# A change to a kernel

A Trainium2 kernel in Tile for eight cores. Each change is traced through the code before it is run; then its result is given, and at the end why.

## The inputs

From the reference program:

~~~python
kernel_name = 'mk_conv_preact_d2_conv_nchw32_a29c12'
~~~

The reference program's inputs, by name, type and shape, before any split over the cores:

~~~text
x: bfloat16 [16, 32, 256, 256]
L0_conv_w_c1: bfloat16 [8, 32]
L0_conv_w_c2: bfloat16 [128, 8]
L0_conv_weight1: bfloat16 [4, 32, 32, 3, 3]
L0_conv_weight2: bfloat16 [4, 32, 32, 3, 3]
L0_conv_weight3: bfloat16 [4, 32, 32, 3, 3]
L1_conv_weight: bfloat16 [32, 32, 64, 64]
L1_conv_bias: bfloat16 [32, 1, 1]
~~~

## The kernel

This version passes the check below.

~~~python
import numpy as np
from concourse import mybir, bass
from concourse.bass import RemoteDMATransfer, Dst
from concourse.libnrt import PhysicalAddress, get_dma_mask_from_physical, logical_to_physical_core_id
from concourse.kernels.custom_comms.mesh import tile_mesh_alltoall_device
BF = mybir.dt.bfloat16
F32 = mybir.dt.float32
ALU = mybir.AluOpType
ACTF = mybir.ActivationFunctionType
AX = mybir.AxisListType
GROUPS = [list(range(8))]
WP = 260
NI = 2
def input_shard_spec():
    return {"x": (("core_a", "core_b", "hbm"), None, None, None)}
def _tables():
    t = {}
    cm = np.arange(128) % 32
    p2 = np.arange(128) % 32
    t["a1"] = np.concatenate(
        [(p2[:, None] // 2 == cm[None, :] // 2) / 8.0, (p2[:, None] == np.arange(32)[None, :]) / 4.0], 1)
    t["rw"] = np.arange(128)[:, None] == 32 + np.arange(64)[None, :]
    t["id128"] = np.eye(128)
    t["i4"] = (p2[:, None] == np.arange(32)[None, :]) * 1.0
    t["m4"] = (np.arange(128)[:, None] // 32 == np.arange(4)[None, :]) * 1.0
    k = np.arange(64)
    kh = (k // 8) * 8 + (k % 2) * 4 + (k % 8) // 2 + 96
    kw = np.arange(64) + 96
    h = np.arange(256)
    ah = 2 * np.pi * ((h[:, None] * kh[None, :]) % 256) / 256
    bw = 2 * np.pi * ((h[:, None] * kw[None, :]) % 256) / 256
    f1 = np.concatenate([np.cos(ah), np.sin(ah)], 1)
    t["f1"] = f1.reshape(128, 2, 128).reshape(128, 256)
    f2c = np.concatenate([np.cos(bw), np.sin(bw)], 1)
    f2s = np.concatenate([-np.sin(bw), np.cos(bw)], 1)
    f2 = np.stack([f2c, f2s], 1).reshape(2, 128, 2, 128)
    t["f2"] = f2.transpose(1, 0, 2, 3).reshape(128, 512)
    cb = np.stack([np.cos(bw) + np.sin(bw), np.cos(bw) - np.sin(bw)], 0)
    t["cb"] = cb.transpose(2, 0, 1).reshape(64, 512)
    g = np.stack([np.cos(ah), np.sin(ah)], 0).reshape(2, 128, 2, 64)
    t["gm"] = g.transpose(0, 3, 2, 1).reshape(128, 256)
    return {n: np.ascontiguousarray(a, dtype=np.float32) for n, a in t.items()}
def kernel(tc, ins, outs):
    nc = tc.nc
    x, out = ins["x"], outs[0]
    w5 = ins["L1_conv_weight"]
    V, S, G, T = nc.vector, nc.scalar, nc.gpsimd, nc.tensor
    pid = nc.sync.partition_id()
    with tc.tile_pool(name="dram", bufs=1, space=bass.MemoryType.DRAM) as dp, \
         tc.tile_pool(name="sb", bufs=1) as sp, \
         tc.tile_pool(name="psc", bufs=3, space=bass.MemoryType.PSUM) as psc, \
         tc.tile_pool(name="psl", bufs=2, space=bass.MemoryType.PSUM) as psl:
        def conv_ps():
            return psc.tile([128, 4, 256], F32, name="cps", tag="cps")
        turn = [0]
        def l1_ps(i=0):
            turn[0] += 1
            if i and turn[0] % 2:
                return conv_ps()[:, 0:2, :].rearrange("p a b -> p (a b)")
            return psl.tile([128, 512], F32, name="lps", tag="lps")[:]
        raws = {}
        def load_rows(i, j, n):
            h = j // 32
            if j % 32 == 0:
                raws[i, h] = sp.tile([128, 32, WP], BF, name="raw", tag=f"big{i}{h}")
            v = x[i].rearrange("c (m g) w -> g c m w", g=4)
            for g in range(4):
                nc.sync.dma_start(out=raws[i, h][32 * g:32 * g + 32, j % 32:j % 32 + n, 2:258], in_=v[g, :, j:j + n, :])
        for j, n in ((0, 16), (16, 16), (32, 16), (48, 8), (56, 8)):
            load_rows(0, j, n)
        dum = sp.tile([128, 2], F32, name="dum")
        V.memset(dum[:], 1.0)
        S.activation(dum[:, 1:2], dum[:, 0:1], ACTF.Sqrt)
        tab = {n: nc.inline_tensor(a, name="tab_" + n) for n, a in _tables().items()}
        def const(n, dt, shape):
            t = sp.tile(shape, dt, name="c_" + n)
            G.dma_start(t[:], tab[n][:])
            return t
        wnat = []
        for ci, nm in enumerate(("L0_conv_weight1", "L0_conv_weight2", "L0_conv_weight3")):
            t = sp.tile([128, 288], BF, name=f"wnat{ci}")
            nc.sync.dma_start(out=t[:], in_=ins[nm].rearrange("e o c a b -> (e o) (c a b)"))
            wnat.append(t)
        biasb = sp.tile([128, 1], BF, name="biasb")
        for g in range(4):
            nc.sync.dma_start(out=biasb[32 * g:32 * g + 32, :], in_=ins["L1_conv_bias"].rearrange("o a b -> o (a b)"))
        a1 = const("a1", F32, [128, 160])
        wc1b = sp.tile([32, 8], BF, name="wc1b")
        G.dma_start(out=wc1b[:], in_=ins["L0_conv_w_c1"].rearrange("k c -> c k"))
        wc2b = sp.tile([8, 4, 32], BF, name="wc2b")
        wc2v = ins["L0_conv_w_c2"].rearrange("(o e) k -> k e o", e=4)
        for e in range(4):
            G.dma_start(out=wc2b[:, e, :], in_=wc2v[:, e, :])
        m4 = const("m4", F32, [128, 4])
        i4 = const("i4", BF, [128, 32])
        Z = sp.tile([128, 260], BF, name="Z")
        V.memset(Z[:], 0.0)
        Z4 = Z[:, 0:256].unsqueeze(1).to_broadcast([128, 4, 256])
        RX = 20
        def ring(n, r):
            t = sp.tile([128, r, WP], BF, name=n)
            if n != "xB":
                G.memset(t[:, :, 0:2], 0.0)
                G.memset(t[:, :, 258:260], 0.0)
            return t
        xB, g1, d1, g2, d2 = ring("xB", RX), ring("g1", 12), ring("d1", 12), ring("g2", 8), ring("d2", 12)
        Wc = [sp.tile([128, 3, 3, 2, 32], BF, name=f"Wc{i}") for i in range(NI)]
        for i in range(NI):
            G.memset(Wc[i][:], 0.0)
        rw = const("rw", BF, [128, 64])
        f1 = const("f1", BF, [128, 256])
        f2 = const("f2", BF, [128, 512])
        id128 = const("id128", BF, [128, 128])
        cb = const("cb", BF, [64, 512])
        gm = const("gm", BF, [128, 256])
        ND = (20, 24)
        bnst = [sp.tile([128, ND[i], 6], F32, name=f"bnst{i}") for i in range(NI)]
        acc = [sp.tile([128, 2, 8], F32, name=f"acc{i}") for i in range(NI)]
        for i in range(NI):
            V.memset(acc[i][:], 0.0)
        def bn(i, col, t, o):
            V.bn_stats(bnst[i][:, col, :], t[:, o:o + 2, 2:258])
        def sums(i, col, t, o, n):
            j1 = sp.tile([128, n, 256], BF, name="junk", tag="recv1")
            S.activation(j1[:], t[:, o:o + n, 2:258], ACTF.Copy, accum_out=acc[i][:, 0, col:col + 1])
            S.activation(j1[:], t[:, o:o + n, 2:258], ACTF.Square, accum_out=acc[i][:, 1, col:col + 1])
        gns, cbias = [], []
        def rsqrt(a):
            V.tensor_scalar(a, a, 1e-5, None, ALU.add)
            S.activation(a, a, ACTF.Sqrt)
            S.activation(dum[:, 1:2], dum[:, 0:1], ACTF.Exp)
            V.reciprocal(a, a)
        def warm(n):
            for _ in range(n):
                pj = conv_ps()
                T.matmul(pj[:, 0:2, :], id128[:], raws[0, 0][:, 0:2, 2:258], start=True, stop=True)
        def weights(i, alone=False):
            mv = sp.tile([128, 2], F32, name=f"mv{i}")
            V.bn_aggr(mv[:], bnst[i][:])
            s2 = sp.tile([128, 2], F32, name=f"s2_{i}")
            sa = sp.tile([128, 2], F32, name=f"sa_{i}")
            V.reduce_sum(sa[:], acc[i][:], axis=AX.X)
            V.tensor_tensor(s2[:, 1:2], mv[:, 0:1], mv[:, 0:1], ALU.mult)
            V.tensor_tensor(s2[:, 1:2], s2[:, 1:2], mv[:, 1:2], ALU.add)
            V.tensor_copy(s2[:, 0:1], mv[:, 0:1])
            V.tensor_scalar(s2[:], s2[:], ND[i] / 32.0, None, ALU.mult)
            V.scalar_tensor_tensor(s2[:], sa[:], 1.0 / 16384.0, s2[:], ALU.mult, ALU.add)
            yield
            ps = l1_ps()
            T.matmul(ps[:, 0:2], a1[:, 0:128], s2[:], start=True, stop=True)
            T.matmul(ps[0:32, 2:3], a1[:, 128:160], s2[:, 0:1], start=True, stop=True)
            yield
            gs = sp.tile([128, 2], F32, name=f"gs{i}")
            V.tensor_copy(gs[:], ps[:, 0:2])
            gn = sp.tile([128, 2], F32, name=f"gn{i}")
            gap = sp.tile([32, 1], F32, name=f"gap{i}")
            V.tensor_copy(gn[:, 0:1], gs[:, 0:1])
            V.tensor_tensor(gn[:, 1:2], gs[:, 0:1], gs[:, 0:1], ALU.mult)
            V.tensor_tensor(gn[:, 1:2], gs[:, 1:2], gn[:, 1:2], ALU.subtract)
            rsqrt(gn[:, 1:2])
            V.tensor_scalar(gap[:], ps[0:32, 2:3], gn[0:32, 0:1], gn[0:32, 1:2], ALU.subtract, ALU.mult)
            gns.append(gn)
            yield
            ps2 = l1_ps()
            T.matmul(ps2[0:8, 0:1], wc1[:], gap[:], start=True, stop=True)
            yield
            hT = sp.tile([8, 1], F32, name=f"hT{i}")
            V.tensor_scalar(hT[:], ps2[0:8, 0:1], 0.0, None, ALU.max)
            yield
            ps3 = l1_ps()
            for g in range(4):
                for e in range(4):
                    T.matmul(ps3[32 * g:32 * g + 32, e:e + 1], wc2[:, e], hT[:], start=True, stop=True)
            yield
            if alone:
                warm(5)
            mx = sp.tile([128, 1], F32, name=f"mx{i}")
            V.reduce_max(mx[:], ps3[:, 0:4], axis=AX.X)
            lg = sp.tile([128, 4], F32, name=f"lg{i}")
            V.tensor_scalar(lg[:], ps3[:, 0:4], mx[:], None, ALU.subtract)
            ex = sp.tile([128, 4], F32, name=f"ex{i}")
            sm = sp.tile([128, 1], F32, name=f"sm{i}")
            S.activation(ex[:], lg[:], ACTF.Exp, scale=1.0 / 30.0)
            if alone:
                edge_xb(i, 0)
                zv = Z[:, 0:2 * RX].rearrange("p (j w) -> p j w", w=2)
                V.tensor_scalar(xB[:, :, 0:2], zv, gn[:, 0:1], None, ALU.add)
                V.tensor_scalar(xB[:, :, 258:260], zv, gn[:, 0:1], None, ALU.add)
            for h in range(2):
                zv = Z[:, 0:64].rearrange("p (j w) -> p j w", w=2)
                V.tensor_scalar(raws[i, h][:, :, 0:2], zv, gn[:, 0:1], None, ALU.add)
                V.tensor_scalar(raws[i, h][:, :, 258:260], zv, gn[:, 0:1], None, ALU.add)
            V.reduce_sum(sm[:], ex[:], axis=AX.X)
            V.reciprocal(sm[:], sm[:])
            V.tensor_tensor(ex[:], ex[:], m4[:], ALU.mult)
            cf = sp.tile([128, 1], F32, name=f"cf{i}")
            V.reduce_sum(cf[:], ex[:], axis=AX.X)
            V.tensor_tensor(cf[:], cf[:], sm[:], ALU.mult)
            D = sp.tile([128, 32], BF, name=f"D{i}")
            V.tensor_scalar(D[:], i4[:], cf[:], None, ALU.mult)
            mb = sp.tile([128, 2], BF, name=f"mb{i}")
            V.tensor_copy(mb[:, 0:1], gn[:, 0:1])
            V.tensor_tensor(mb[:, 1:2], gn[:, 0:1], mb[:, 0:1], ALU.subtract)
            yield
            yield
            pw = conv_ps()
            for ci in range(3):
                wv = wnat[ci][:].rearrange("p (c k) -> p c k", k=9)
                for r in range(2):
                    for ky in range(3):
                        g = ky + r
                        for kx in range(3):
                            o = (kx * 2 + r) * 32
                            T.matmul(pw[32 * g:32 * g + 32, ci, o:o + 32], wv[:, :, ky * 3 + kx], D[:],
                                     start=True, stop=True)
            if alone:
                warm(3)
            pv = pw[:, 0:3, 0:192].rearrange("p i (k r o) -> p i k r o", k=3, r=2)
            for pr, r in ((slice(0, 96), 0), (slice(32, 64), 1), (slice(64, 128), 1)):
                V.tensor_scalar(Wc[i][pr, 0, :, r, :], pv[pr, 0, :, r, :], gn[pr, 1:2], None, ALU.mult)
            for ci in (1, 2):
                for pr, r in ((slice(0, 96), 0), (slice(32, 64), 1), (slice(64, 128), 1)):
                    S.copy(Wc[i][pr, ci, :, r, :], pv[pr, ci, :, r, :])
            yield
            yield
            pb = l1_ps()
            for half in range(2):
                for dx in range(3):
                    T.matmul(pb[64 * half:64 * half + 64, 0:2], Wc[i][:, 0, dx].rearrange("p r o -> p (r o)"), mb[:],
                             start=(dx == 0), stop=(dx == 2))
            yield
            cbi = sp.tile([128, 1], F32, name=f"cbi{i}")
            V.reduce_sum(cbi[:], pb[:, 0:2], axis=AX.X)
            V.tensor_scalar(cbi[:], cbi[:], -1.0, None, ALU.mult)
            cbias.append(cbi)
        def first_stats():
            col = 0
            for k, (j, nd, na) in enumerate(((0, 5, 6), (16, 5, 6), (32, 5, 6), (48, 3, 2), (56, 2, 4))):
                t, o = raws[0, j // 32], j % 32
                for n in range(nd):
                    bn(0, col, t, o + 2 * n)
                    col += 1
                sums(0, k, t, o + 2 * nd, na)
        bias = sp.tile([128, 1], F32, name="bias")
        nbias = sp.tile([128, 1], F32, name="nbias")
        wc1 = sp.tile([32, 8], F32, name="wc1")
        wc2 = sp.tile([8, 4, 32], F32, name="wc2")
        W2 = sp.tile([128, 4, 64, 64], BF, name="W2")
        G.memset(W2[:], 0.0)
        def build_w2(hf):
            wn = sp.tile([128, 2, 32, 64], BF, name="wn", tag="av")
            for s2 in range(2):
                for s in (2 * hf, 2 * hf + 1):
                    nc.sync.dma_start(out=wn[32 * s2:32 * s2 + 32, s % 2],
                                      in_=w5[:, :, bass.ds(pid * 8 + (4 * s2 + s), 1), :].rearrange("c o x y -> c o (x y)"))
                    if s2 or s:
                        row = 64 - pid * 8 - (4 * s2 + s)
                    else:
                        row = ((8 - pid) % 8) * 8
                    nc.sync.dma_start(out=wn[64 + 32 * s2:96 + 32 * s2, s % 2],
                                      in_=w5[:, :, bass.ds(row, 1), :].rearrange("c o x y -> c o (x y)"))
            for s2 in range(2):
                for s in (2 * hf, 2 * hf + 1):
                    G.tensor_copy(W2[32 * s2:32 * s2 + 32, s, :, 32 * s2:32 * s2 + 32],
                                  wn[32 * s2:32 * s2 + 32, s % 2].rearrange("c o y -> c y o"))
                    pr = slice(64 + 32 * s2, 96 + 32 * s2)
                    sv = wn[pr, s % 2].rearrange("c o y -> c y o")
                    G.tensor_copy(W2[pr, s, 0:1, 32 * s2:32 * s2 + 32], sv[:, 0:1, :])
                    G.tensor_copy(W2[pr, s, 1:64, 32 * s2:32 * s2 + 32], sv[:, 63:0:-1, :])
        def segs(j0, j1, *mods):
            j = j0
            while j < j1:
                n = min([j1 - j] + [m - (j + off) % m for off, m in mods])
                yield j, n
                j += n
        def load_xb(u):
            vb = x[0][:, 2:254, :].rearrange("c (m g) w -> g c m w", g=4)
            o = 4 * u % RX
            lo, hi = max(4 * u, 1), min(4 * u + 4, 64)
            if hi > lo:
                for g in range(4):
                    nc.sync.dma_start(out=xB[32 * g:32 * g + 32, o + lo - 4 * u:o + hi - 4 * u, 2:258],
                                      in_=vb[g, :, lo - 1:hi - 1, :])
            for g in range(2):
                if u == 0:
                    nc.sync.dma_start(out=xB[64 + 32 * g:96 + 32 * g, 0, 2:258], in_=x[0, :, g, :])
                if u == 16:
                    nc.sync.dma_start(out=xB[32 * g:32 * g + 32, o, 2:258], in_=x[0, :, 254 + g, :])
        def edge_xb(i, u):
            mean = gns[i][:, 0:1]
            if u == 0:
                V.tensor_scalar(xB[0:64, 0, :], Z[0:64, :], mean[0:64], None, ALU.add)
            if u == 16:
                V.tensor_scalar(xB[64:128, 64 % RX, :], Z[64:128, :], mean[64:128], None, ALU.add)
        def make_xb(i, u):
            lo, hi = max(4 * u, 1), min(4 * u + 4, 65)
            for j, n in segs(lo, hi, (-1, 32), (0, RX)):
                S.copy(xB[0:64, j % RX:j % RX + n, :], raws[i, (j - 1) // 32][64:128, (j - 1) % 32:(j - 1) % 32 + n, :])
            lo, hi = 4 * u, min(4 * u + 4, 64)
            if hi > lo:
                o = lo % RX
                V.tensor_copy(xB[64:128, o:o + hi - lo, :], raws[i, lo // 32][0:64, lo % 32:lo % 32 + hi - lo, :])
            edge_xb(i, u)
        places = []
        def piece():
            places[0]()
        def mms(i, ci, u, A, B, bmax, res=None):
            ps = conv_ps()
            for b in range(2):
                j0 = 4 * u + 2 * b
                if j0 > 64:
                    break
                if b:
                    piece()
                hi = min(j0 + 2, 65)
                ha, hb = A(max(j0, 1), hi), B(j0, min(hi, bmax + 1))
                for k in range(max(len(ha), len(hb))):
                    for dx in range(3):
                        w = Wc[i][:, ci, dx].rearrange("p r o -> p (r o)")
                        for half, hs in ((0, ha), (1, hb)):
                            if k < len(hs):
                                j, n, t, o = hs[k]
                                T.matmul(ps[64 * half:64 * half + 64, j - 4 * u:j - 4 * u + n, :], w,
                                         t[:, o:o + n, 1 + dx:257 + dx], start=(dx == 0), stop=(dx == 2 and not res))
                    if res:
                        for half, hs in ((0, ha), (1, hb)):
                            if k < len(hs):
                                j, n, t, o = hs[k]
                                t, o = res[half](j)
                                T.matmul(ps[64 * half:64 * half + 64, j - 4 * u:j - 4 * u + n, :], rw[:],
                                         t[:, o:o + n, 2:258], start=False, stop=True)
            return ps
        def src_ring(t, r, *mods):
            return lambda a, b: [(j, n, t, j % r) for j, n in segs(a, b, (0, r), *mods)]
        def src_raw(i):
            return lambda a, b: [(j, n, raws[i, (j - 1) // 32], (j - 1) % 32) for j, n in segs(a, b, (-1, 32))]
        def conv1(i, u):
            ps = mms(i, 0, u, src_raw(i), src_ring(xB, RX), 64)
            cbi = cbias[i]
            def ev(pr, j, n):
                S.activation(g1[pr, j % 12:j % 12 + n, 2:258], ps[pr, j - 4 * u:j - 4 * u + n, :], ACTF.Identity,
                             bias=cbi[pr, :])
            if u == 0:
                ev(slice(0, 128), 1, 3)
                ev(slice(96, 128), 0, 1)
                V.memset(g1[64:96, 0, 2:258], 0.0)
            elif u < 16:
                ev(slice(0, 128), 4 * u, 4)
            else:
                ev(slice(0, 96), 64, 1)
                V.memset(g1[96:128, 64 % 12, 2:258], 0.0)
            if u < 16:
                o = 4 * u % 12
                V.tensor_copy(d1[0:64, o:o + 4, :], g1[64:128, o:o + 4, :])
            for j, n in segs(max(4 * u, 1), min(4 * u + 4, 65), (0, 12), (-1, 12)):
                V.tensor_copy(d1[64:128, (j - 1) % 12:(j - 1) % 12 + n, :], g1[0:64, j % 12:j % 12 + n, :])
        def conv2(i, u):
            ps = mms(i, 1, u, src_ring(g1, 12), src_ring(d1, 12), 63)
            if u == 0:
                S.copy(g2[:, 1:4, 2:258], ps[:, 1:4, :])
                S.copy(g2[64:128, 0, 2:258], ps[64:128, 0, :])
                V.memset(g2[0:64, 0, 2:258], 0.0)
            elif u < 16:
                o = 4 * u % 8
                S.copy(g2[:, o:o + 4, 2:258], ps[:])
            else:
                S.copy(g2[0:64, 0, 2:258], ps[0:64, 0, :])
                V.memset(g2[64:128, 0, 2:258], 0.0)
            for j, n in segs(max(4 * u, 1), min(4 * u + 4, 65), (0, 8), (0, 12)):
                V.tensor_copy(d2[64:128, j % 12:j % 12 + n, :], g2[0:64, j % 8:j % 8 + n, :])
            if u < 16:
                for j, n in segs(4 * u, 4 * u + 4, (0, 8), (1, 12)):
                    V.tensor_copy(d2[0:64, (j + 1) % 12:(j + 1) % 12 + n, :], g2[64:128, j % 8:j % 8 + n, :])
        x1d = [dp.tile([32, 65, 4, 256], BF, name=f"x1d{i}", addr_space="Local") for i in range(NI)]
        st2 = [sp.tile([128, 2, 18], F32, name=f"st2_{i}") for i in range(NI)]
        for i in range(NI):
            G.memset(st2[i][:], 0.0)
        late = []
        def squares():
            while late:
                i, pr, s, t, col = late.pop(0)
                jk = sp.tile([128, 4, 256], BF, name="jk", tag="jk")
                S.activation(jk[pr, s, :], t, ACTF.Square, bias=nbias[pr, :], accum_out=st2[i][pr, 1, col:col + 1])
        def conv3(i, u, xr):
            ps = mms(i, 2, u, src_ring(d2, 12, (-1, 32)), src_ring(g2, 8, (0, RX)), 64,
                     (lambda j: (raws[i, (j - 1) // 32], (j - 1) % 32), lambda j: (xB, j % RX)))
            if not i and u + 5 < 17:
                load_xb(u + 5)
            dv = x1d[i][:].rearrange("c j g w -> g c j w")
            o = 4 * (u % 2)
            def add(pr, s, col):
                t = xr[pr, s.start + o:s.stop + o, :]
                V.scalar_tensor_tensor(t, ps[pr, s, :], bias[pr, :], Z4[pr, s, :], ALU.add, ALU.add,
                                       accum_out=st2[i][pr, 0, col:col + 1])
                late.append((i, pr, s, t, col))
            if u == 0:
                add(slice(0, 128), slice(1, 4), 0)
                add(slice(96, 128), slice(0, 1), 17)
            elif u < 16:
                add(slice(0, 128), slice(0, 4), u)
            else:
                add(slice(0, 96), slice(0, 1), 16)
            if u == 1:
                for g in range(4):
                    nc.sync.dma_start(out=dv[g, :, 1:8, :], in_=xr[32 * g:32 * g + 32, 1:8, :])
                nc.sync.dma_start(out=dv[3, :, 0, :], in_=xr[96:128, 0, :])
            elif u == 16:
                for g in range(3):
                    nc.sync.dma_start(out=dv[g, :, 64, :], in_=xr[32 * g:32 * g + 32, 0, :])
            elif u % 2 == 1:
                v = u // 2
                for g in range(4):
                    nc.sync.dma_start(out=dv[g, :, 8 * v:8 * v + 8, :], in_=xr[32 * g:32 * g + 32, :, :])
        x1T = {}
        def load_x1t(i, hc, e):
            if e == 0:
                x1T[i, hc] = sp.tile([128, 16, 2, 256], BF, name="x1T", tag=f"big{i}{hc}")
            src = x1d[i][:].rearrange("c j g w -> c (j g) w")[:, 3:259, :].rearrange("c (p t) w -> p c t w", t=2)
            nc.sync.dma_start(out=x1T[i, hc][16 * e:16 * e + 16], in_=src[16 * e:16 * e + 16, 16 * hc:16 * hc + 16])
        xrs = {}
        def conv_all(hook, end):
            for t in range(17 + 19):
                for i in range(NI):
                    s = t - 17 * i
                    if not 0 <= s < 19:
                        continue
                    if s < 17:
                        conv1(i, s)
                    piece()
                    if 2 <= s < 18:
                        conv2(i, s - 2)
                    piece()
                    squares()
                    if s >= 3 and (s - 3) % 2 == 0 and s < 19:
                        xrs[i] = sp.tile([128, 8, 256], BF, name="xr", tag="xr", bufs=2)
                    if s == 18:
                        xrs[i, 8] = sp.tile([128, 8, 256], BF, name="xr", tag="xr", bufs=2)
                    if 3 <= s:
                        conv3(i, s - 3, xrs[i])
                    if i and s + 2 < 17:
                        make_xb(i, s + 2)
                    if not i and 0 < s < 3:
                        load_xb(s + 2)
                    if not i and s == 14:
                        edge_xb(0, 16)
                    if s == 17:
                        conv2(i, 16)
                    if s == 18:
                        conv3(i, 16, xrs[i, 8])
                    piece()
                    done = (s - 4) // 2 if s < 18 else 8
                    was = (s - 5) // 2
                    for hc, first in ((0, 12), (1, 18)):
                        if s >= first:
                            for e in range(0 if s == first else was, done):
                                load_x1t(i, hc, e)
                    if i == 0 and s == 16:
                        make_xb(1, 0)
                        make_xb(1, 1)
                end(t)
                hook(t)
        r2s = {}
        def gn2(i):
            s2 = sp.tile([128, 2], F32, name=f"s22_{i}")
            V.reduce_sum(s2[:], st2[i][:], axis=AX.X)
            V.tensor_scalar(s2[:], s2[:], 1.0 / 16384.0, None, ALU.mult)
            V.tensor_tensor(s2[:, 0:1], s2[:, 0:1], bias[:], ALU.subtract)
            yield
            ps = l1_ps()
            T.matmul(ps[:, 0:2], a1[:, 0:128], s2[:], start=True, stop=True)
            yield
            gs = sp.tile([128, 2], F32, name=f"gs2{i}")
            V.tensor_copy(gs[:], ps[:, 0:2])
            r2 = sp.tile([128, 1], F32, name=f"r2{i}")
            V.tensor_tensor(r2[:], gs[:, 0:1], gs[:, 0:1], ALU.mult)
            V.tensor_tensor(r2[:], gs[:, 1:2], r2[:], ALU.subtract)
            rsqrt(r2[:])
            V.tensor_scalar(r2[:], r2[:], 1.0 / 65536.0, None, ALU.mult)
            r2s[i] = r2
        AT, spec, recv1, mixed, recv2, Tp, Vt = ({} for _ in range(7))
        def st1(i, c0):
            if c0 == 0:
                AT[i] = sp.tile([128, 2, 128, 32], BF, name="AT", tag="av")
            xt = x1T[i, c0 // 16]
            ps = l1_ps(i)
            pv = ps.rearrange("p (a c k) -> p a c k", a=2, c=2)
            for wt in range(2):
                for c in range(2):
                    for t in range(2):
                        T.matmul(pv[:, wt, c, :], xt[:, c0 % 16 + c, t, wt * 128:wt * 128 + 128],
                                 f1[:, t * 128:t * 128 + 128], start=(t == 0), stop=(t == 1))
            o = AT[i][:, :, :, c0:c0 + 2]
            iv = pv.rearrange("p a c k -> p a k c")
            if c0 % 4 == 0:
                S.copy(o, iv)
            else:
                V.tensor_copy(o, iv)
        f2v = f2[:].rearrange("p (a b f) -> p a b f", a=2, b=2)
        def st2p(i, q0):
            if q0 == 0:
                spec[i] = sp.tile([128, 8, 256], BF, name="spec", tag="spec")
            ps = l1_ps(i)
            for q in range(8):
                for e in range(2):
                    n = 0
                    for wt in range(2):
                        for cs in range(2):
                            k0 = cs * 64 + 2 * (q0 + q)
                            T.matmul(ps[64 * e:64 * e + 64, q * 64:q * 64 + 64],
                                     AT[i][:, wt, k0:k0 + 2, :].rearrange("p s c -> p (s c)"),
                                     f2v[:, wt, cs, 64 * e:64 * e + 64], start=(n == 0), stop=(n == 3))
                            n += 1
            o = spec[i][:, q0 // 4:q0 // 4 + 2, :].rearrange("p a f -> p (a f)")
            S.activation(o, ps, ACTF.Copy, scale=r2s[i][:])
        def a2a1(i):
            recv1[i] = sp.tile([128, 8, 256], BF, name="recv1", tag="recv1")
            tile_mesh_alltoall_device(tc, recv1[i][:], spec[i][:], replica_groups=GROUPS)
        def mix(i, spl):
            if spl == 0:
                mixed[i] = sp.tile([128, 8, 128], BF, name="mixed", tag="mixed")
            ps = l1_ps(i)
            pv = ps.rearrange("p (k b) -> p k b", k=64)
            for sph in range(2):
                s = spl * 2 + sph
                for kw in range(64):
                    T.matmul(pv[64 * sph:64 * sph + 64, kw, :], W2[:, s, kw, :],
                             recv1[i][:, :, s * 64 + kw], start=True, stop=True)
            V.tensor_copy(mixed[i][:, :, spl * 64:spl * 64 + 64].rearrange("p r f -> p f r"), pv)
        def a2a2(i):
            recv2[i] = sp.tile([128, 8, 128], BF, name="recv2", tag="recv2")
            tile_mesh_alltoall_device(tc, recv2[i][:], mixed[i][:], replica_groups=GROUPS)
        def tpose(i, r0):
            if r0 == 0:
                Tp[i] = sp.tile([64, 64, 32], BF, name="Tp", tag="spec")
            ps = l1_ps(i)
            for r in range(2):
                for spl in range(2):
                    n = (r * 2 + spl) * 128
                    T.matmul(ps[0:64, n:n + 128], recv2[i][:, r0 + r, spl * 64:spl * 64 + 64], id128[:],
                             start=True, stop=True)
            S.copy(Tp[i][:, r0 * 8:r0 * 8 + 16, :].rearrange("p k o -> p (k o)"), ps[0:64, :])
        def inv_a(i, o0):
            if o0 == 0:
                Vt[i] = sp.tile([128, 32, 256], BF, name="Vt", tag="av")
            ps = l1_ps(i)
            for o in range(2):
                for v in range(2):
                    T.matmul(ps[64 * v:64 * v + 64, o * 256:o * 256 + 256], Tp[i][:, :, o0 + o],
                             cb[:, v * 256:v * 256 + 256], start=True, stop=True)
            S.copy(Vt[i][:, o0:o0 + 2, :].rearrange("p o w -> p (o w)"), ps)
        def inv_b(i, o0, t):
            xt = x1T[i, o0 // 16]
            ps = l1_ps(i)
            T.matmul(ps, gm[:, t * 128:t * 128 + 128],
                     Vt[i][:, o0:o0 + 2, :].rearrange("p o w -> p (o w)"), start=True, stop=True)
            xv = xt[:, o0 % 16:o0 % 16 + 2, t, :]
            V.tensor_tensor(xv, ps.rearrange("p (o w) -> p o w", o=2), xv, ALU.add)
        def inverse(i):
            ops = []
            for n in range(18):
                if n < 16:
                    ops.append(lambda n=n: inv_a(i, 2 * n))
                if n >= 2:
                    for t in range(2):
                        ops.append(lambda n=n, t=t: inv_b(i, 2 * n - 4, t))
            return ops
        NS = 4
        rbuf = sp.tile([128, NS, 7, 512], BF, name="rbuf")
        oall = out.rearrange("(r i) c (p t) w -> i c p r (t w)", i=NI, t=2)
        oown = out.rearrange("(r i) c (p t) w -> r i p c (t w)", i=NI, t=2)
        def gather(i, c_lo, c_hi):
            def xch(c):
                return x1T[i, c // 16][:, c % 16].rearrange("p t w -> p (t w)")
            with tc.collective(replica_groups=GROUPS, shared_outs=[rbuf[:]], sems=2 * NS, alternate_barrier_sems=True) as cc:
                for arm in tc.SwitchCoreId([mybir.EngineType.Pool], n=128):
                    r = arm.logical % 8
                    phys = [logical_to_physical_core_id(arm.logical - r + s, arm.node_id_4) for s in range(8)]
                    pas = [PhysicalAddress.from_phys(p, node_id=arm.node_id_4) for p in phys]
                    if r == 0:
                        masks = [get_dma_mask_from_physical(arm.pa.phys, p) for p in phys]
                        tot = sum(bin(get_dma_mask_from_physical(p, arm.pa.phys)).count("1") for p in phys[1:])
                        free = 0xffff
                        eng = {}
                        for s in sorted(range(1, 8), key=lambda s: bin(masks[s]).count("1")):
                            e = masks[s] & free
                            eng[s] = e & -e
                            free &= ~eng[s]
                        cc.wait_entry_barrier(synchronizes=[rbuf[:]])
                        def credit(c):
                            k = c % NS
                            sem = cc.sems[NS + k]
                            cc.remote_sem_update(sem, pid=pas[1].pnc, routing_id=pas[1].rid, dma_engine_mask=eng[1],
                                                 release=[rbuf[:, k]])
                            cc.remote_dma_fused([RemoteDMATransfer(
                                dma_engine_mask=eng[s],
                                dst=Dst(rid=pas[s].rid, pnc=pas[s].pnc, write_sem=sem.sem)) for s in range(2, 8)])
                        for c in range(c_lo, c_hi):
                            k = c % NS
                            if c % 4 == 0:
                                nc.gpsimd.dma_start(out=oown[0, i][:, c:c + 4, :],
                                                    in_=x1T[i, c // 16][:, c % 16:c % 16 + 4].rearrange("p c t w -> p c (t w)"))
                            cc.wait_inc(cc.sems[k], tot, acquire=[rbuf[:, k]])
                            nc.gpsimd.dma_start(out=oall[i, c][:, 1:8, :], in_=rbuf[:, k])
                            if c - 1 >= c_lo and c - 1 + NS < c_hi:
                                credit(c - 1)
                    else:
                        mask = get_dma_mask_from_physical(arm.pa.phys, phys[0])
                        for c in range(c_lo, c_hi):
                            k = c % NS
                            if c - NS >= c_lo:
                                cc.wait_inc(cc.sems[NS + k], 1, block_collective=True)
                            cc.remote_dma(rbuf[:, k, r - 1, :], xch(c), remote_sem=cc.sems[k],
                                          pid=pas[0].pnc, routing_id=pas[0].rid, dma_engine_mask=mask)
        def schedule():
            for u in range(3):
                load_xb(u)
            first_stats()
            V.tensor_copy(wc1[:], wc1b[:])
            V.tensor_copy(wc2[:], wc2b[:])
            V.tensor_copy(bias[:], biasb[:])
            V.tensor_scalar(nbias[:], bias[:], -1.0, None, ALU.mult)
            for _ in weights(0, True):
                pass
            slots = {}
            def put(k, f):
                slots.setdefault(k, []).append(f)
            w1 = weights(1)
            for n in range(14):
                put(66 + 2 * n, lambda: next(w1, None))
            g2n = gn2(0)
            at = 112
            for n in range(3):
                put(at + 2 * n, lambda: next(g2n, None))
            at = 118
            for n in range(16):
                put(at + n // 2, lambda n=n: st1(0, 2 * n))
            at += 8
            for n in range(4):
                put(at + n, lambda n=n: st2p(0, 8 * n))
            at += 4
            put(at, lambda: a2a1(0))
            at += 10
            for n in range(2):
                put(at + n, lambda n=n: mix(0, n))
            at += 2
            put(at, lambda: a2a2(0))
            at += 9
            for n in range(4):
                put(at + n, lambda n=n: tpose(0, 2 * n))
            at += 4
            ops = inverse(0)
            for k, f in enumerate(ops):
                put(at + k // 2, f)
            put(at + len(ops) // 2, lambda: gather(0, 0, 20))
            now = [0]
            def place():
                for f in slots.pop(now[0], ()):
                    f()
                now[0] += 1
            def end(t):
                now[0] = 6 * t + 6
                for k in sorted(k for k in slots if k < now[0]):
                    for f in slots.pop(k):
                        f()
            def hook(t):
                if t in (0, 1, 3, 5):
                    load_rows(1, (t + 1) // 2 * 16, 16)
                if t in (2, 7):
                    build_w2(t // 7)
                if 3 <= t <= 10:
                    k = t - 3
                    rt, o = raws[1, k // 4], (k % 4) * 8
                    for n in range(3):
                        bn(1, 3 * k + n, rt, o + 2 * n)
                    sums(1, k, rt, o + 6, 2)
            places.append(place)
            conv_all(hook, end)
            squares()
            g2n = gn2(1)
            next(g2n, None)
            for n in range(16):
                st1(1, 2 * n)
                if n in (2, 6):
                    next(g2n, None)
            for n in range(4):
                st2p(1, 8 * n)
            a2a1(1)
            gather(0, 20, 25)
            mix(1, 0)
            mix(1, 1)
            a2a2(1)
            gather(0, 25, 32)
            for n in range(4):
                tpose(1, 2 * n)
            for f in inverse(1):
                f()
            gather(1, 0, 32)
        ET = mybir.EngineType
        with tc.manual_schedule(engines={ET.PE, ET.DVE, ET.Activation, ET.SP}):
            schedule()
~~~

## The check

Each version is built for the chip and then run in the instruction-level simulator with its race detector on. The run must end, and the outputs must be finite and agree with the reference within bounds. A version can fail by a data race, a semaphore race, a deadlock, NaN or inf, wrong values, a read of memory that it has not written, or a refusal by the build. The simulator fills memory that was never written with NaN and refuses most reads of bytes that still belong to an earlier tile. Tile gives a tile its slot at its first write; tiles of one tag take their slots in the order in which the code first writes them, while other ready work may be reordered; a deadlock over slots is found when the kernel is built. The race detector takes semaphore waits and drains, with what follows from them, as order. Queue order serves between TensorE's matmuls and transposes, except in the row-tile case below; on another engine it does not order a compute instruction's write after an earlier compute instruction's read, whatever the distance. It also counts as data races, when nothing orders them, two engines on one PSUM bank and 32-partition quadrant, reads included; two matmuls from different row tiles of one tiling mode into one bank and quadrant; and two Pool instructions in which different Q7 cores both read or both write the same 16 partitions, the cores being counted from each operand's start partition. A wait on an engine's compute instruction covers its earlier compute instructions. Most reads of SBUF or PSUM bytes last written under another tensor's name are refused, padding included.

## Change 1, to the kernel above

~~~diff
--- before.py
+++ after.py
@@ -600,7 +600,8 @@
                                 nc.gpsimd.dma_start(out=oown[0, i][:, c:c + 4, :],
                                                     in_=x1T[i, c // 16][:, c % 16:c % 16 + 4].rearrange("p c t w -> p c (t w)"))
                             cc.wait_inc(cc.sems[k], tot, acquire=[rbuf[:, k]])
-                            nc.gpsimd.dma_start(out=oall[i, c][:, 1:8, :], in_=rbuf[:, k])
+                            nc.gpsimd.dma_start(out=oall[i, c][:, 1:5, :], in_=rbuf[:, k, 0:4])
+                            nc.gpsimd.dma_start(out=oall[i, c][:, 5:8, :], in_=rbuf[:, k, 4:7])
                             if c - 1 >= c_lo and c - 1 + NS < c_hi:
                                 credit(c - 1)
                     else:
@@ -626,7 +627,7 @@
                 slots.setdefault(k, []).append(f)
             w1 = weights(1)
             for n in range(14):
-                put(66 + 2 * n, lambda: next(w1, None))
+                put(66 + 5 * n // 2, lambda: next(w1, None))
             g2n = gn2(0)
             at = 112
             for n in range(3):
@@ -651,7 +652,7 @@
             ops = inverse(0)
             for k, f in enumerate(ops):
                 put(at + k // 2, f)
-            put(at + len(ops) // 2, lambda: gather(0, 0, 20))
+            put(at + len(ops) // 2, lambda: gather(0, 0, 32))
             now = [0]
             def place():
                 for f in slots.pop(now[0], ()):
@@ -685,11 +686,9 @@
             for n in range(4):
                 st2p(1, 8 * n)
             a2a1(1)
-            gather(0, 20, 25)
             mix(1, 0)
             mix(1, 1)
             a2a2(1)
-            gather(0, 25, 32)
             for n in range(4):
                 tpose(1, 2 * n)
             for f in inverse(1):
~~~

### Trace

1. Diff, in order.
 - Hunk 1: core 0's store of `rbuf[:, k]` becomes two Pool DMAs, with parts `0:4` to `1:5` and `4:7` to `5:8`. It touches rbuf slot k, the DRAM output, and the credit's release.
 - Hunk 2: the steps of `weights(1)` move from slots `66 + 2 * n` to `66 + 5 * n // 2`. It touches psl, psc, Wc[1], cbias and the raws[1] edges.
 - Hunk 3: the first gather covers channels 0..31 instead of 0..19.
 - Hunk 4: the two later gathers of image 0 are removed.

2. Hunk 1, shapes. `oall[i, c]` is [p, r, 512] with eight r. `1:5` against `rbuf[:, k, 0:4]` is [128,4,512] on both sides; `5:8` against `4:7` is [128,3,512]. Together they cover sources 0..6 and destinations 1..7 once, with no overlap. A sender writes `rbuf[:, k, r - 1, :]`, so r=1 lands in 0 and goes to row 1, and r=7 lands in 6 and goes to row 7. The mapping is unchanged. Both are SBUF to DRAM with equal dtype and 128 outer partitions, which is legal from Pool.

3. Hunk 1, order. Does the second DMA read before arrival? `cc.wait_inc(cc.sems[k], tot, acquire=[rbuf[:, k]])` precedes both and names the whole slot, so each half depends on it. Can a credit leave while one half is still being read? The DMA page of the Trainium skill says that DMAs from one queue do not complete in order. `credit(c - 1)` opens with `remote_sem_update(..., release=[rbuf[:, k]])`, over the full slot, and both reads overlap that region. Tile tracks each access, so the update must wait for both completions. The fused update to cores 2..7 has no release of its own, but it follows the update on Pool, whose semaphore wait holds the issuing sequencer; the skill puts DMA waits on that sequencer before dispatch. This closes on the `release` list.

4. Hunk 2, slot values. n=0..13 gives 66, 68, 71, 73, 76, 78, 81, 83, 86, 88, 91, 93, 96, 98. The generator needs twelve calls: statistics, group matmul, gn, ps2, hT, ps3, softmax with edges, an empty one, pw with Wc, an empty one, pb, cbi. So `cbias.append` runs at n=11, slot 93. Slots 96 and 98 hit `next(w1, None)` on a finished generator.

5. Consumers. Time t owns slots 6t..6t+5, and `end(t)` flushes any leftover. Slot 93 is in t=15. `make_xb(1, 0)` runs at t=16 and needs gns[1] (slot 71) and the raws[1] edge columns (slot 81, t=13). `conv1(1, 0)` at t=17 needs Wc[1] (slot 86) and cbias[1] (slot 93). All are earlier in program order. At the front, the last `bn(1, ...)` comes in `hook(10)`, and slot 66 is t=11.

6. PSUM after the move. Could pw deadlock the three conv slots? Slot 86 is t=14, offset 2, inside conv2(0,13). The tiles in order are conv3 of t=13, conv1 of t=14, conv2 of t=14, then pw. pw takes the slot of t=13's conv3, whose `add` reads are already earlier on DVE. conv3 of t=14 then takes conv1's slot, already evacuated. D was made at slot 81, so PE waits on nothing behind it. pw has its own banks, so conv2's groups keep their bits. Slots 68, 73, 78 and 91 take psl tiles that are read at 71, 76, 81 and 93. The next psl user is gn2 at about 114. No cycle.

7. Hunk 3, is the data ready? `at` runs 118, 126, 130, 140, 142, 151, 155. `inverse(0)` has 16 + 32 = 48 operations, two per slot, at 155..178. The gather sits at 179, so the last `inv_b` (channels 30, 31) precedes it. x1T[0,1] is complete, and nothing retakes tags big00 or big01 afterwards.

8. Flow control over 32 channels. Senders wait at c=4..31, 28 times, seven per slot. Core 0 credits c-1=0..27, also 28, so no credit is missing or left over. For c=4, slot 0, the credit for channel 0 goes out during c=1, before core 0 waits for channel 4 at c=4. At the end, c=28 credits 27 and nothing is owed. `gather(1, 0, 32)` runs the same counts. The own-core store fires at c=0,4,...,28, covering all 32.

9. Hunk 4, what goes with the blocks? Channels 20..31 were the only work of the removed calls, now done earlier. Every core drops the same two collectives, so the order stays matched: alltoall pair, gather, alltoall pair, gather. `a2a1(1)` may start later on Pool, which costs time only; the gather needs nothing from image 1. Each gather asks for `sems=2 * NS` and names rbuf in `shared_outs`, so with the entry barrier its reuse by image 1 waits for the last two-part reads. The internals of `alternate_barrier_sems` are not printed.

10. Weighing. Bounds, counts and order hold in every hunk. The riskiest new access is the pair of reads of `rbuf[:, k]` against the next remote write; `release=[rbuf[:, k]]` closes it. The remaining doubt is the unprinted barrier handling with fewer collectives. The forecast is a pass.

Verdict before the run: it passes the check (chance of passing: 87 in 100).

### Result

The version passed the check.

## Why change 1 passed

A near version read memory that it had not written, or went out of bounds:

~~~text
concourse.bass_interp.WorkerFailure: Worker process crashed during simulation: 1 (exit code 1), 2 (exit code 1), 3 (exit code 1), 4 (exit code 1), 5 (exit code 1), 6 (exit code 1), 7 (exit code 1), 8 (exit code 1)
Worker 1 raised RuntimeError: Attempt to read data for sbuf tensor bnst1_188 (id: 33) accessed memory that's partially uninitialized
(The other workers' errors are in this exception's `raised`, and on stderr.)
~~~

From that version to this one:

~~~diff
--- before.py
+++ after.py
@@ -628,5 +628,5 @@
             w1 = weights(1)
             for n in range(14):
-                put(65 + 5 * n // 2, lambda: next(w1, None))
+                put(66 + 5 * n // 2, lambda: next(w1, None))
             g2n = gn2(0)
             at = 112
~~~

The place most easily broken is the start of `weights(1)`. Its first step runs `V.bn_aggr(mv[:], bnst[i][:])` over all 24 records of `bnst[1]`, which no memset covers. Those records come only from `hook(t)` for t = 3..10: `bn(1, 3 * k + n, rt, o + 2 * n)` with k = t - 3, so `hook(10)` writes the last three, 21..23.

Time t owns slots 6t..6t+5. In `conv_all`, `end(t)` stands before `hook(t)`, so anything put in slots 60..65 is issued before `hook(10)`. The near version's n = 0 gives 65, so `bn_aggr` is issued ahead of the writes of records 21..23; a dependency cannot wait for a write that comes later in the program. The message names `bnst1_188` as "partially uninitialized", which fits. `acc[1]` is also read early there, but `V.memset(acc[i][:], 0.0)` covers it.

The line `put(66 + 5 * n // 2, ...)` keeps this right: n = 0 lands on slot 66, the first of t = 11, after `hook(10)`. The first slot was also 66 before the change. The wider spacing still ends in time: the cbias step is slot 93, in t = 15, before `conv1(1, 0)` at t = 17.

The deciding rule comes from the code's order of `end(t)` and `hook(t)`; the message confirms it.

On a chip. No chip run of this version is shown, and a pass in the simulator leaves that open.

The trace in hindsight. Step 5 decided it: the last `bn(1, ...)` is in `hook(10)` and slot 66 belongs to t = 11, the margin that the near version lost by one slot. Step 6 is false where it puts slot 86 "inside conv2(0,13)": at t = 14 the call is `conv2(i, s - 2)`, so conv2(0,12). Step 8 is loose, not false, in "before core 0 waits for channel 4 at c=4": `cc.wait_inc` itself holds nothing there; core 0's wait is that of the store that reads `rbuf[:, k]`. Step 3's claim that the fused update follows, and step 9's barrier handling, rested on lines not printed; the pass settles both for the simulator only.

To carry over. When a change moves a generator's steps among numbered slots, find the last producer of what the first step reads and check which side of the loop's `end` and `hook` calls the new slot falls on.
